# A change to a kernel

A Trainium2 kernel in raw Bass. Each change is traced through the code before it is run; then its result is given, and at the end why.

## The inputs

The reference program's inputs, by name, type and shape:

~~~text
x: float32 [128, 128, 128]
adj: float32 [128, 128, 128]
L0_gnn_W_rel: float32 [128, 128]
L0_gnn_b_rel: float32 [128]
L0_gnn_W_root: float32 [128, 128]
L0_gnn_ln_gamma: float32 [128]
L0_gnn_ln_beta: float32 [128]
L0_ffn_Wg: float32 [8, 128]
L0_ffn_bg: float32 [8]
L0_ffn_W1: float32 [8, 512, 128]
L0_ffn_b1: float32 [8, 512]
L0_ffn_W2: float32 [8, 128, 512]
L0_ffn_b2: float32 [8, 128]
~~~

## The kernel

This version passes the check below. Parts that the changes do not touch are left out, as marked.

~~~python
from contextlib import ExitStack
import concourse.bass as bass
from concourse import mybir
F32 = mybir.dt.float32
BF16 = mybir.dt.bfloat16
I32 = mybir.dt.int32
U32 = mybir.dt.uint32
ALU = mybir.AluOpType
ACT = mybir.ActivationFunctionType
X = mybir.AxisListType.X
EPS = 1e-5
def build_gnn_moe(nc, x, adj_t, w_rel, b_rel, w_root, gamma, beta, w_gate, b_gate, w1, b1, w2b, out):
    P = 128
    GROUPS, GB = x.shape[0], x.shape[2]
    GRAPHS = GROUPS * GB
    T = GRAPHS * P
    E = w_gate.shape[1]
    H = w1.shape[2]
    HC = H // P
    PAIR = [(a, b) for a in range(E) for b in range(a + 1, E)]
    PAIRS = len(PAIR)
    CAP = T + P
    ROWS = PAIRS * CAP + P
    TILES = T // P + PAIRS - 1
    HALVES = 2
    META_ID, META_GAP, META_FIRST, META_R, META_S = range(P, P + 5)
    ROW = P + 8
    RING = 8
    routed = nc.dram_tensor("routed_rows", [ROWS, ROW], F32).ap()
    w1_fold = nc.dram_tensor("w1_fold", [E, P, H], F32).ap()
    with ExitStack() as ctx:
        def sb(name, shape, dt=F32):
            return ctx.enter_context(nc.sbuf_tensor(name, shape, dt))
        def sem(name):
            return ctx.enter_context(nc.semaphore(name))
        bank = [ctx.enter_context(nc.psum_tensor(f"bank{i}", [P, 512], F32)) for i in range(8)]
# ... lines 37 to 70 left out
        adj_in = sb("adj_in", [P, 4, GB, P])
# ... lines 72 to 129 left out
        params_loaded = sem("params_loaded")
# ... lines 131 to 142 left out
        xstat_done = sem("xstat_done")
        ystat_done = sem("ystat_done")
        xmv_done = sem("xmv_done")
        ymv_done = sem("ymv_done")
        var_ready = sem("var_ready")
        root_ready = sem("root_ready")
        recip_done = sem("recip_done")
        scale_ready = sem("scale_ready")
        n_ready = sem("n_ready")
        xl_ready = sem("xl_ready")
# ... lines 153 to 157 left out
        x1_ready = sem("x1_ready")
# ... lines 159 to 212 left out
        N_PARAMS = 6
        SP_FILLS = 10
        N_CONST = 27
        N_CODES = PAIRS + 3 + (E - 2) + (E - 2) + 1
        def at_least(eng, s, value):
            if isinstance(value, int) and value <= 0:
                return
            eng.wait_ge(s, value)
        def apart(eng):
            eng.sem_inc(waits_passed, 1)
        ROUND = 8
        def num(t, c):
            return ROUND * t + c
        def uses(t, c, ring):
            return t * (ROUND // ring) + c // ring + 1
        def pipeline(eng, step, first_full, n, lag_end):
            rounds = (n - first_full) // ROUND
            for i in range(first_full):
                step(0, i)
            with eng.Fori(0, rounds) as t:
                for c in range(ROUND):
                    step(t, first_full + c)
            for i in range(first_full + ROUND * rounds, n + lag_end):
                step(0, i)
        def runs(t, c, lag, n):
            i = ROUND * t + c if isinstance(t, int) else None
            return i is None or 0 <= i - lag < n
        A_FULL, A_LAG = 5, 4
        def fold_of(t, c):
            return c if isinstance(t, int) and 0 <= c < E // 2 else None
        def run_a(eng, step):
            pipeline(eng, step, A_FULL, GROUPS - 2, 2 + A_LAG)
        B_FULL = 7
        def run_b(eng, step):
            pipeline(eng, step, B_FULL, TILES - 4, 5)
        block = ctx.enter_context(nc.Block())
        @block.sync
        def _(sp):
            def load_x(t, c):
                g, p = num(t, c), c % 4
                at_least(sp, xl_ready, g - 3)
                at_least(sp, n_ready, g - 3)
                sp.dma_start(x_in[:, p, :, :], x[g]).then_inc(x_loaded[p], 16)
            def load_adj(t, c):
                g, p = num(t, c), c % 4
                at_least(sp, conv_done, g - 3)
                sp.dma_start(adj_in[:, p, :, :], adj_t[g]).then_inc(adj_loaded[p], 16)
            load_x(0, 0)
            for dst, src in ((gamma_s[:, :], gamma), (beta_s[:, :], beta), (w_rel_s[:, :], w_rel),
                             (w_root_s[:, :], w_root), (w_gate_s[:, :], w_gate),
                             (b_gate_s[:, :], b_gate.partition_broadcast(P))):
                sp.dma_start(dst, src).then_inc(params_loaded, 16)
            sp.dma_start(b_rel_s[:, :], b_rel.partition_broadcast(P)).then_inc(bias_loaded, 16)
            load_adj(0, 0)
            load_x(0, 1)
            load_adj(0, 1)
            sp.wait_ge(pool_step, N_CONST)
            sp.dma_start(routed[PAIRS * CAP:ROWS, :], fill[:, :]).then_inc(fill_stored, 16)
            def load_w1(part):
                e = 2 * part
                sp.dma_start(w1_raw[:, e:e + 2, :], w1[e:e + 2].rearrange("e p h -> p e h")).then_inc(w1_raw_loaded[part], 16)
                if part == 0:
                    sp.dma_start(b1_s[0:1, :, :], b1.unsqueeze(0)).then_inc(w1_raw_loaded[part], 16)
            def store_w1(e):
                sp.wait_ge(fold_ready, e + 1)
                sp.dma_start(w1_fold[e], w1_new[:, e, :]).then_inc(fold_stored, 16)
            def step(t, c):
                if runs(t, c, -2, GROUPS):
                    load_x(t, c + 2)
                    load_adj(t, c + 2)
                if isinstance(t, int) and c < 2:
                    for part in ((0, 1), (2, 3))[c]:
                        load_w1(part)
                if isinstance(t, int) and c >= GROUPS:
                    for e in (2 * (c - GROUPS), 2 * (c - GROUPS) + 1):
                        store_w1(e)
            run_a(sp, step)
            BOUNDED = "the arithmetic of the table keeps each value in the bounds that the shapes give"
            def fill_ends(eng, which_engine, pairs):
                eng.wait_ge(ends_ready, 1)
                _, at = nc.values_load_multi_w_load_instructions(
                    ends[0:1, pairs], engines=[which_engine], min_val=0, max_val=ROWS - P,
                    skip_runtime_bounds_check_because=BOUNDED)
                for end in at:
                    eng.dma_start(routed[bass.ds(end, P), :], fill[:, :]).then_inc(fill_stored, 16)
            fill_ends(sp, mybir.EngineType.SP, slice(0, SP_FILLS))
            sp.wait_ge(entry_ready, 1)
            for lag, at, src in ((0, slice(0, 1), slice(0, 1)), (2, slice(1, 5), slice(1, 5)), (3, slice(5, 9), slice(1, 5))):
                sp.dma_start(table[0:1, lag:lag + HALVES * P, at], entry[:, :, src],
                             allow_slow_non_contiguous=True).then_inc(table_ready, 16)
            sp.wait_ge(fold_stored, 16 * E)
            sp.wait_ge(table_ready, 16 * 3)
            def read_table(t, c):
                s = num(t, c)
                at = slice(s + 4, s + 5) if isinstance(s, int) else bass.ds(s + 4, 1)
                _, (row, *experts) = nc.values_load_multi_w_load_instructions(
                    table[0:1, at, 0:9].rearrange("p a c -> p (a c)"), engines=[mybir.EngineType.SP], min_val=0,
                    max_val=ROWS - P, skip_runtime_bounds_check_because=BOUNDED)
                experts = [nc.s_assert_within(v, 0, 1 if k % 2 else E - 2, skip_runtime_bounds_check_because=BOUNDED)
                           for k, v in enumerate(experts)]
                return row, experts[0:4], experts[4:8]
            def load_rows(t, c, row):
                s, r = num(t, c), c % RING
                if not isinstance(s, int) or s >= RING:
                    sp.wait_ge(stored[r], 16 * (uses(t, c, RING) - 1))
                sp.dma_start(xin[:, r, :], routed[bass.ds(row, P), :]).then_inc(xin_loaded[r], 16)
            def load_w1a(t, c, a, new):
                s, p = num(t, c), c % 2
                at_least(sp, ha_done, s - 1)
                sp.dma_start(w1a[p][:, :], w1_fold[bass.ds(a, 1), :, :].rearrange("a p c -> p (a c)"),
                             cond=new).then_inc(w1a_loaded[p], 16)
            def load_w1b(t, c, b, new):
                s, p = num(t, c), c % 2
                at_least(sp, hb_done, s - 1)
                sp.dma_start(w1b[p][:, :], w1_fold[bass.ds(b + 1, 1), :, :].rearrange("a p c -> p (a c)"),
                             cond=new).then_inc(w1b_loaded[p], 16)
            def load_w2a(t, c, a, new):
                s, p = num(t, c), c % 2
                at_least(sp, ya_done, s - 1)
                at_least(sp, skip_ready, s - 1)
                sp.dma_start(w2a[p][:, :], w2b[bass.ds(a, 1), :, :].rearrange("a p c -> p (a c)"),
                             cond=new).then_inc(w2a_loaded[p], 16)
            def load_w2b(t, c, b, new):
                s, p = num(t, c), c % 2
                at_least(sp, yb_done, s - 1)
                at_least(sp, skip_ready, s - 1)
                sp.dma_start(w2b_s[p][:, :], w2b[bass.ds(b + 1, 1), :, :].rearrange("a p c -> p (a c)"),
                             cond=new).then_inc(w2b_loaded[p], 16)
            def step_b(t, c):
                if isinstance(t, int) and c + 1 >= TILES:
                    return
                row, (a, new_a, b, new_b), (a2, new_a2, b2, new_b2) = read_table(t, c)
                if runs(t, c, -4, TILES):
                    if isinstance(t, int) and c == -4:
                        rows_are_there()
# ... lines 348 to 355 left out
            def rows_are_there():
                sp.wait_ge(fill_stored, 16 * (PAIRS + 1))
                for r in range(RING):
                    sp.wait_ge(scattered[r], 16 * GB * (GROUPS // RING))
            for i in range(-4, 0):
                step_b(0, i)
# ... lines 362 to 365 left out
        def _(pool):
            made = [0]
            def make(ins):
                made[0] += 1
                ins.then_inc(pool_step, 1)
            def settle():
                pool.wait_ge(pool_step, made[0])
# ... lines 373 to 429 left out
            def new_ids(t, c):
                r = c % RING
                pool.wait_ge(scattered[r], 16 * GB * (uses(t, c, RING) - 1))
                apart(pool)
                ids = rows_s[:, r, :, META_ID].bitcast(I32)
                nc.gpsimd.tensor_scalar(ids, ids, RING * GB * P, None, ALU.add).then_inc(id_ready, 1)
            def scatter(t, c):
                g, r = num(t, c), c % RING
                pool.wait_ge(place_ready, g + 1)
                pool.wait_ge(id_ready, g + 1)
                apart(pool)
                for b in range(GB):
                    pool.indirect_dma_start(
                        out=routed, out_offset=bass.IndirectOffsetOnAxis(ap=place_i[:, r, b:b + 1], axis=0),
                        in_=rows_s[:, r, b, :], in_offset=None).then_inc(scattered[r], 16)
            def step(t, c):
                if runs(t, c, 4, GROUPS):
                    scatter(t, c - 4)
                if runs(t, c, RING - 3, GROUPS - RING):
                    new_ids(t, c + 3)
            run_a(pool, step)
            def step_b(t, c):
                if runs(t, c, 1, TILES):
                    s, r, q = num(t, c - 1), (c - 1) % RING, (c - 1) % 4
                    pool.wait_ge(y_ready, s + 1)
                    apart(pool)
                    pool.indirect_dma_start(
                        out=out, out_offset=bass.IndirectOffsetOnAxis(ap=xin[:, r, META_ID:META_ID + 1].bitcast(I32), axis=0),
                        in_=y_s[:, q, :], in_offset=None, bounds_check=T - 1, oob_is_err=False).then_inc(stored[r], 16)
            run_b(pool, step_b)
        @block.scalar
        def _(act):
            def roots(t, c, x_too, y_too):
                act.wait_ge(var_ready, num(t, c) + 2)
                at = slice(0, 3) if x_too and y_too else slice(0, 3, 2) if x_too else slice(1, 2)
                nc.scalar.activation(root[:, at, :], var[:, at, :], ACT.Sqrt).then_inc(root_ready, 1)
            def rel_out(t, c):
                g, p = num(t, c), c % 2
                act.wait_ge(rel_done, g + 1)
                at_least(act, conv_done, g - 1)
                nc.scalar.activation(rel_s[:, p, :, :], ps_rel[:, :].rearrange("p (b t) -> p b t", b=GB),
                                     ACT.Copy).then_inc(rel_ready, 1)
            def norm_x(t, c):
                g, p, q = num(t, c), c % 2, c % 4
                act.wait_ge(scale_ready, g + 1)
                act.wait_ge(x_loaded[q], 16 * uses(t, c, 4))
                at_least(act, nT_done, g - 1)
                for b in range(GB):
                    last = nc.scalar.activation(n_s[:, p, b, :], x_in[:, q, b, :], ACT.Identity,
                                                bias=coef[:, 1, 2, b:b + 1], scale=coef[:, 0, 2, b:b + 1])
                last.then_inc(n_ready, 1)
                at_least(act, x1_ready, g - 3)
                for b in range(GB):
                    last = nc.scalar.activation(xl_s[:, q, b, :], x_in[:, q, b, :], ACT.Identity,
                                                bias=coef[:, 1, 0, b:b + 1], scale=skip[:, b:b + 1])
                last.then_inc(xl_ready, 1)
            def x1T_out(t, c):
                g, p = num(t, c), c % 2
                act.wait_ge(x1T_done, g + 1)
                at_least(act, gate_done, g - 1)
                nc.scalar.activation(x1T[:, p, :, :], ps_x1T[:, :].rearrange("p (b t) -> p b t", b=GB),
                                     ACT.Copy).then_inc(x1T_ready, 1)
            def hT_out(t, c):
                g, p = num(t, c), c % 2
                act.wait_ge(nT_done, g + 1)
                at_least(act, conv_done, g - 1)
                nc.scalar.activation(hT[:, p, :, :], ps_nT[:, :].rearrange("p (b t) -> p b t", b=GB),
                                     ACT.Identity, bias=beta_s[:, 0:1], scale=gamma_s[:, 0:1]).then_inc(hT_ready, 1)
            def step(t, c):
                if runs(t, c, 1, GROUPS):
                    rel_out(t, c - 1)
                if runs(t, c, 0, GROUPS):
                    norm_x(t, c)
                if runs(t, c, 2, GROUPS):
                    x1T_out(t, c - 2)
                if runs(t, c, 0, GROUPS):
                    hT_out(t, c)
                x_too, y_too = runs(t, c, -1, GROUPS), runs(t, c, 2, GROUPS)
                if x_too or y_too:
                    roots(t, c, x_too, y_too)
            roots(0, -1, True, False)
            act.wait_ge(params_loaded, 16 * N_PARAMS)
            run_a(act, step)
            BOUNDED = "the arithmetic of the table keeps each value in the bounds that the shapes give"
            nc.scalar.activation(unused[:, :], forced[:, 0, 0:1], ACT.Exp)
            act.wait_ge(ends_ready, 1)
            _, list_ends = nc.values_load_multi_w_load_instructions(
                ends[0:1, SP_FILLS:PAIRS], engines=[mybir.EngineType.Activation], min_val=0, max_val=ROWS - P,
                skip_runtime_bounds_check_because=BOUNDED)
            for end in list_ends:
                act.dma_start(routed[bass.ds(end, P), :], fill[:, :]).then_inc(fill_stored, 16)
            def norm(t, c):
                s, r, p = num(t, c), c % RING, c % 2
                act.wait_ge(xin_loaded[r], 16 * uses(t, c, RING))
                at_least(act, xT_done, s - 1)
                nc.scalar.activation(yn[:, p, :], xin[:, r, 0:P], ACT.Identity,
                                     bias=xin[:, r, META_S:META_S + 1], scale=xin[:, r, META_R:META_R + 1]).then_inc(yn_ready, 1)
            def exps(t, c):
                s, q = num(t, c), c % 4
                act.wait_ge(gaps_ready, s + 1)
                at_least(act, weight_ready, s - 3)
                nc.scalar.activation(powers[:, q, :], gaps[:, q, :], ACT.Exp).then_inc(powers_ready, 1)
            def relu_a(t, c):
                s, p = num(t, c), c % 2
                act.wait_ge(ha_done, s + 1)
                at_least(act, ya_done, s - 1)
                nc.scalar.activation(h_a[:, p, :], ps_ha[p][:, :], ACT.Relu).then_inc(ha_ready, 1)
            def xT_out(t, c):
                s, p = num(t, c), c % 2
                act.wait_ge(xT_done, s + 1)
                at_least(act, hb_done, s - 1)
                nc.scalar.activation(xT[:, p, :], ps_xT[p][:, 0:P], ACT.Copy, bias=1.0).then_inc(xT_ready, 1)
            def step_b(t, c):
                if runs(t, c, -2, TILES):
                    norm(t, c + 2)
                if runs(t, c, -1, TILES):
                    exps(t, c + 1)
                if runs(t, c, 0, TILES):
                    relu_a(t, c)
                if runs(t, c, -1, TILES):
                    xT_out(t, c + 1)
            for s in range(2):
                norm(0, s)
            exps(0, 0)
            xT_out(0, 0)
            run_b(act, step_b)
        @block.vector
        def _(dve):
            steps = [0]
            def link(ins):
                steps[0] += 1
                ins.then_inc(dve_step, 1)
                dve.wait_ge(dve_step, steps[0])
            def x_stats(t, c, some):
                q = c % 4
                dve.wait_ge(x_loaded[q], 16 * uses(t, c, 4))
                for b in some:
                    last = nc.vector.bn_stats(xstat[:, b, :], x_in[:, q, b, :])
                if GB - 1 in some:
                    last.then_inc(xstat_done, 1)
            def x_aggr(t, c):
                dve.wait_ge(xstat_done, num(t, c) + 1)
                apart(dve)
                for b in range(GB):
                    last = nc.vector.bn_aggr(mv[:, 0, b, :], xstat[:, b, :])
                last.then_inc(xmv_done, 1)
            def y_stats(t, c):
                r = c % RING
                dve.wait_ge(x1_ready, num(t, c) + 1)
                for b in range(GB):
                    last = nc.vector.bn_stats(ystat[:, b, :], rows_s[:, r, b, 0:P])
                last.then_inc(ystat_done, 1)
            def y_aggr(t, c):
                dve.wait_ge(ystat_done, num(t, c) + 1)
                apart(dve)
                for b in range(GB):
                    last = nc.vector.bn_aggr(mv[:, 1, b, :], ystat[:, b, :])
                last.then_inc(ymv_done, 1)
            def vars_(t, c, x_too, y_too):
                i = num(t, c)
                if x_too:
                    dve.wait_ge(xmv_done, i + 2)
                if y_too:
                    dve.wait_ge(ymv_done, i - 1)
                at_least(dve, root_ready, i + 1)
                if x_too:
                    last = nc.vector.tensor_scalar(var[:, 2, :], mv[:, 0, :, 1], 1.0 + EPS, EPS * EPS, ALU.mult, ALU.add)
                at = slice(0 if x_too else 1, 2 if y_too else 1)
                nc.vector.tensor_scalar(var[:, at, :], mv[:, at, :, 1], EPS, None, ALU.add).then_inc(var_ready, 1)
            def recip(t, c, x_too, y_too):
                i = num(t, c)
                dve.wait_ge(root_ready, i + 1)
                if x_too:
                    at_least(dve, n_ready, i)
                    at_least(dve, xl_ready, i)
                at = slice(0, 3) if x_too and y_too else slice(0, 3, 2) if x_too else slice(1, 2)
                nc.vector.reciprocal(coef[:, 0, at, :], root[:, at, :]).then_inc(recip_done, 1)
            def shifts(t, c, x_too, y_too):
                dve.wait_ge(recip_done, num(t, c) + 1)
                at = slice(0 if x_too else 1, 2 if y_too else 1)
                last = nc.vector.scalar_tensor_tensor(out=coef[:, 1, at, :], in0=mv[:, at, :, 0], scalar=-1.0, in1=coef[:, 0, at, :],
                                                      op0=ALU.mult, op1=ALU.mult)
                if x_too:
                    nc.vector.tensor_scalar(skip[:, :], coef[:, 0, 0, :], 1.0, None, ALU.add)
                    last = nc.vector.scalar_tensor_tensor(out=coef[:, 1, 2, :], in0=mv[:, 0, :, 0], scalar=-1.0, in1=coef[:, 0, 2, :],
                                                          op0=ALU.mult, op1=ALU.mult)
                last.then_inc(scale_ready, 1)
            def x1(t, c):
                g, p, q, r = num(t, c), c % 2, c % 4, c % RING
                dve.wait_ge(conv_done, g + 1)
                dve.wait_ge(xl_ready, g + 1)
                dve.wait_ge(id_ready, g + 1)
                nc.vector.scalar_tensor_tensor(out=rows_s[:, r, :, 0:P], in0=ps_conv[p][:, :].rearrange("p (b t) -> p b t", b=GB),
                                               scalar=0.0, in1=xl_s[:, q, :, :], op0=ALU.max, op1=ALU.add).then_inc(x1_ready, 1)
            def score_mul(t, c):
                i = num(t, c)
                dve.wait_ge(gate_done, i - 2)
                nc.vector.tensor_tensor(score_m[:, :, :], ps_gate[:, 0:GB * E].rearrange("p (b e) -> p b e", b=GB),
                                        coef[:, 0, 1, :].unsqueeze(2).to_broadcast([P, GB, E]), ALU.mult).then_inc(scored, 1)
            def score_add(t, c):
                dve.wait_ge(scored, num(t, c) - 2)
                nc.vector.tensor_tensor(score[:, :, :], score_m[:, :, :], b_gate_s[:, :].unsqueeze(1).to_broadcast([P, GB, E]),
                                        ALU.add).then_inc(score_ready, 1)
            def meta_norm(t, c):
                i, r = num(t, c), (c - 3) % RING
                dve.wait_ge(scale_ready, i + 1)
                nc.vector.tensor_copy(rows_s[:, r, :, META_R:META_S + 1], coef[:, :, 1, :].rearrange("p k b -> p b k"))
            def top(t, c):
                dve.wait_ge(score_ready, num(t, c) + 1)
                apart(dve)
                for b in range(GB):
                    last = nc.vector.max(top8[:, b, :], score[:, b, :])
                last.then_inc(top_ready, 1)
            def find(t, c):
                dve.wait_ge(top_ready, num(t, c) + 1)
                apart(dve)
                for b in range(GB):
                    last = nc.vector.max_index(which[:, b, :], top8[:, b, :], score[:, b, :])
                last.then_inc(which_ready, 1)
            def meta_gate(t, c):
                r = c % RING
                nc.vector.tensor_tensor(rows_s[:, r, :, META_GAP], top8[:, :, 1], top8[:, :, 0], ALU.subtract)
                dve.wait_ge(which_ready, num(t, c) + 1)
                nc.vector.tensor_tensor(bits[:, :, :], one_i[:, :, :], which[:, :, 0:2], ALU.logical_shift_left).then_inc(bits_ready, 1)
                nc.vector.tensor_tensor(rows_s[:, r, :, META_FIRST], which[:, :, 0], which[:, :, 1], ALU.is_gt)
            def codes(t, c):
                dve.wait_ge(bits_ready, num(t, c) + 1)
                nc.vector.tensor_tensor(code[:, :], bits[:, :, 0], bits[:, :, 1], ALU.add).then_inc(code_ready, 1)
            def buckets(t, c):
                g, q = num(t, c), c % 4
                dve.wait_ge(code_ready, g + 1)
                if isinstance(t, int) and g == 0:
                    dve.wait_ge(codes_ready, N_CODES)
                at_least(dve, rank_done, g - 2)
                nc.vector.tensor_tensor(hot[:, q, :, :], code[:, :].unsqueeze(2).to_broadcast([P, GB, PAIRS]),
                                        codes_f[:, :].unsqueeze(1).to_broadcast([P, GB, PAIRS]), ALU.is_equal).then_inc(hot_ready, 1)
            def place(t, c):
                g, q = num(t, c), c % 4
                dve.wait_ge(rank_done, g + 1)
                nc.vector.tensor_tensor(placed[:, :, :], hot[:, q, :, :], ps_rank[:, 0:GB * PAIRS].rearrange("p (b e) -> p b e", b=GB),
                                        ALU.mult).then_inc(placed_ready, 1)
            def place_int(t, c):
                g, r = num(t, c), c % RING
                dve.wait_ge(placed_ready, g + 1)
                with nc.allow_low_precision(reason="one term of each sum is a row's number, the others are zero"):
                    nc.vector.tensor_reduce(place_i[:, r, :], placed[:, :, :], X, ALU.add).then_inc(place_ready, 1)
            def fold_add(e):
                dve.wait_ge(fold_done, e + 1)
                nc.vector.tensor_tensor(w1_new[:, e, :], w1_raw[:, e, :], ps_fold[:, :], ALU.add).then_inc(fold_ready, 1)
            x_stats(0, 0, range(GB))
            x_aggr(0, 0)
            vars_(0, -1, True, False)
            dve.wait_ge(bias_loaded, 16)
            link(nc.vector.tensor_copy(b_part[:, 0, :], b_rel_s[:, :]))
            link(nc.vector.tensor_tensor(b_rest[:, 0, :], b_rel_s[:, :], b_part[:, 0, :], ALU.subtract))
            link(nc.vector.tensor_copy(b_part[:, 1, :], b_rest[:, 0, :]))
            link(nc.vector.tensor_tensor(b_rest[:, 1, :], b_rest[:, 0, :], b_part[:, 1, :], ALU.subtract))
            nc.vector.tensor_copy(b_part[:, 2, :], b_rest[:, 1, :]).then_inc(split_ready, 1)
            def step(t, c):
                def now(part, lag):
                    if runs(t, c, lag, GROUPS):
                        part(t, c - lag)
                x_too, y_too = runs(t, c, 0, GROUPS), runs(t, c, 3, GROUPS)
                if x_too or y_too:
                    recip(t, c, x_too, y_too)
                if runs(t, c, -1, GROUPS):
                    x_stats(t, c + 1, range(0, 1))
                if x_too or y_too:
                    shifts(t, c, x_too, y_too)
                if y_too:
                    score_mul(t, c)
                if runs(t, c, -1, GROUPS):
                    x_stats(t, c + 1, range(1, GB))
                if y_too:
                    score_add(t, c)
                if isinstance(t, int) and fold_of(t, c - 1) is not None:
                    fold_add(2 * fold_of(t, c - 1) + 1)
                if isinstance(t, int) and c == 0:
                    dve.wait_ge(rows_picked, 3)
                    link(nc.vector.tensor_tensor(b_sum[:, :], b_row[:, 0, :], b_row[:, 1, :], ALU.add))
                    link(nc.vector.tensor_tensor(b_sum[:, :], b_sum[:, :], b_row[:, 2, :], ALU.add))
                    nc.vector.tensor_copy(b_rel3[:, :, :], b_sum[:, :].unsqueeze(1).to_broadcast([P, GB, P])).then_inc(bias_ready, 1)
                    dve.wait_ge(gate_mean_done, 1)
                    nc.vector.tensor_tensor(w_gate_c[:, :], w_gate_s[:, :], ps_gate[:, 0:E], ALU.add).then_inc(gate_w_ready, 1)
                now(x1, 2)
                if y_too:
                    meta_norm(t, c)
                now(top, 3)
                now(y_stats, 2)
                now(place, 4)
                if runs(t, c, -1, GROUPS):
                    x_aggr(t, c + 1)
                now(find, 3)
                now(place_int, 4)
                now(y_aggr, 2)
                now(meta_gate, 3)
                x_next, y_now = runs(t, c, -1, GROUPS), runs(t, c, 2, GROUPS)
                if x_next or y_now:
                    vars_(t, c, x_next, y_now)
                now(codes, 3)
                if fold_of(t, c) is not None:
                    fold_add(2 * fold_of(t, c))
                now(buckets, 3)
            run_a(dve, step)
            dve.wait_ge(lengths_done, 1)
            nc.vector.tensor_copy(ends[:, :], ps_rank[:, 0:PAIRS]).then_inc(ends_ready, 1)
            link(nc.vector.scalar_tensor_tensor(out=length_i[:, :], in0=ps_rank[:, 0:PAIRS], scalar=float(P - 1), in1=base_f[:, :],
                                                op0=ALU.add, op1=ALU.subtract))
            link(nc.vector.tensor_scalar(tiles_i[:, :], length_i[:, :], 7, None, ALU.logical_shift_right))
            nc.vector.tensor_copy(tiles_bf[:, :], tiles_i[:, :]).then_inc(tiles_ready, 1)
            dve.wait_ge(tilesT_done, 1)
# ... lines 741 to 758 left out
            def gap_own(t, c):
                s, r, q = num(t, c), c % RING, c % 4
                dve.wait_ge(xin_loaded[r], 16 * uses(t, c, RING))
                at_least(dve, powers_ready, s - 3)
                nc.vector.tensor_tensor(gaps[:, q, 0:1], xin[:, r, META_GAP:META_GAP + 1], xin[:, r, META_FIRST:META_FIRST + 1],
                                        ALU.mult).then_inc(gap_first, 1)
            def gap_other(t, c):
                s, r, q = num(t, c), c % RING, c % 4
                dve.wait_ge(gap_first, s + 1)
                nc.vector.tensor_tensor(gaps[:, q, 1:2], xin[:, r, META_GAP:META_GAP + 1], gaps[:, q, 0:1],
                                        ALU.subtract).then_inc(gaps_ready, 1)
            def weigh_sum(t, c):
                s, q = num(t, c), c % 4
                dve.wait_ge(powers_ready, s + 1)
                nc.vector.tensor_tensor(denom[:, :], powers[:, q, 0:1], powers[:, q, 1:2], ALU.add).then_inc(denom_ready, 1)
            def weigh_over(t, c):
                dve.wait_ge(denom_ready, num(t, c) + 1)
                nc.vector.reciprocal(inverse[:, :], denom[:, :]).then_inc(inverse_ready, 1)
            def weigh(t, c):
                s, q = num(t, c), c % 4
                dve.wait_ge(inverse_ready, s + 1)
                nc.vector.tensor_scalar(weight[:, q, :], powers[:, q, :], inverse[:, 0:1], None, ALU.mult).then_inc(weight_ready, 1)
            def add_a(t, c):
                s, p, r, q = num(t, c), c % 2, c % RING, c % 4
                dve.wait_ge(weight_ready, s + 1)
                dve.wait_ge(w2a_loaded[p], 16 * uses(t, c, 2))
                nc.vector.scalar_tensor_tensor(out=skip_a[:, :], in0=w2a[p][:, H:H + P], scalar=weight[:, q, 0:1], in1=xin[:, r, 0:P],
                                               op0=ALU.mult, op1=ALU.add).then_inc(skip_a_ready, 1)
            def add_b(t, c):
                s, p, q = num(t, c), c % 2, c % 4
                dve.wait_ge(skip_a_ready, s + 1)
                dve.wait_ge(w2b_loaded[p], 16 * uses(t, c, 2))
                nc.vector.scalar_tensor_tensor(out=skip_ab[:, :], in0=w2b_s[p][:, H:H + P], scalar=weight[:, q, 1:2], in1=skip_a[:, :],
                                               op0=ALU.mult, op1=ALU.add).then_inc(skip_ready, 1)
            def join_a(t, c):
                s, p, q = num(t, c), c % 2, c % 4
                dve.wait_ge(yb_done, s + 1)
                dve.wait_ge(skip_ready, s + 1)
                nc.vector.scalar_tensor_tensor(out=half_y[:, :], in0=ps_y[p][:, 0:P], scalar=weight[:, q, 0:1], in1=skip_ab[:, :],
                                               op0=ALU.mult, op1=ALU.add).then_inc(half_ready, 1)
            def join_b(t, c):
                s, p, r, q = num(t, c), c % 2, c % RING, c % 4
                dve.wait_ge(half_ready, s + 1)
                if isinstance(s, int):
                    if s >= 4:
                        dve.wait_ge(stored[(s - 4) % RING], 16 * uses(0, s - 4, RING))
                else:
                    dve.wait_ge(stored[(c - 4) % RING], 16 * uses(t, c - 4, RING))
                nc.vector.scalar_tensor_tensor(out=y_s[:, q, :], in0=ps_y[p][:, P:2 * P], scalar=weight[:, q, 1:2], in1=half_y[:, :],
                                               op0=ALU.mult, op1=ALU.add).then_inc(y_ready, 1)
            def relu_b(t, c):
                s, p = num(t, c), c % 2
                dve.wait_ge(hb_done, s + 1)
                at_least(dve, yb_done, s - 1)
                nc.vector.tensor_scalar(h_b[:, p, :], ps_hb[p][:, :], 0.0, None, ALU.max).then_inc(hb_ready, 1)
            def step_b(t, c):
                def now(part, lag):
                    if runs(t, c, lag, TILES):
                        part(t, c - lag)
# ... lines 818 to 831 left out
        def _(pe):
            def blk(bank_, b):
                return bank_[:, b * P:(b + 1) * P]
            def pairs(b):
                return ps_rank[:, b * PAIRS:(b + 1) * PAIRS]
            ranks = ps_rank[:, 0:GB * PAIRS]
            def rank_after(t, c):
                g, q = num(t, c), c % 4
                pe.wait_ge(placed_ready, g + 1)
                for b in range(GB - 1):
                    nc.tensor.matmul(ps_rank[:, 0:(b + 1) * PAIRS].rearrange("p (b e) -> p b e", e=PAIRS), ones_bf[:, :],
                                     hot[:, q, b + 1, :].unsqueeze(1).to_broadcast([P, b + 1, PAIRS]), start=False, stop=False, skip_group_check=True)
                return nc.tensor.matmul(ranks, after_bf[:, :], hot[:, q, :, :], start=False, stop=True, skip_group_check=True)
            def rank(t, c):
                g, q = num(t, c), c % 4
                pe.wait_ge(hot_ready, g + 1)
                for b in range(GB - 1):
                    nc.tensor.matmul(ps_rank[:, (b + 1) * PAIRS:GB * PAIRS].rearrange("p (b e) -> p b e", e=PAIRS), ones_bf[:, :],
                                     hot[:, q, b, :].unsqueeze(1).to_broadcast([P, GB - 1 - b, PAIRS]), start=False, stop=False, skip_group_check=True)
                nc.tensor.matmul(ranks, before_bf[:, :], hot[:, q, :, :], start=False, stop=True, skip_group_check=True).then_inc(rank_done, 1)
            def conv(t, c):
                g, p, q = num(t, c), c % 2, c % 4
                pe.wait_ge(rel_ready, g + 1)
                pe.wait_ge(adj_loaded[q], 16 * uses(t, c, 4))
                for b in range(GB):
                    last = nc.tensor.matmul(blk(ps_conv[p], b), adj_in[:, q, b, :], rel_s[:, p, b, :], start=False, stop=b == GB - 1)
                last.then_inc(conv_done, 1)
            def turn_x1(t, c):
                g, r = num(t, c), c % RING
                pe.wait_ge(x1_ready, g + 1)
                at_least(pe, x1T_ready, g)
                for b in range(GB):
                    last = nc.tensor.transpose(blk(ps_x1T, b), rows_s[:, r, b, 0:P], ident[:, :])
                last.then_inc(x1T_done, 1)
            def turn_n(t, c):
                g, p = num(t, c), c % 2
                pe.wait_ge(n_ready, g + 1)
                at_least(pe, hT_ready, g)
                for b in range(GB):
                    last = nc.tensor.transpose(blk(ps_nT, b), n_s[:, p, b, :], ident[:, :])
                last.then_inc(nT_done, 1)
            def rel_root(t, c):
# ... lines 874 to 876 left out
                for b in range(GB):
                    last = nc.tensor.matmul(blk(ps_rel, b), hT[:, p, b, :], w_rel_s[:, :], start=True, stop=True)
                last.then_inc(rel_done, 1)
                at_least(pe, x1_ready, g - 1)
                if isinstance(t, int) and c == 0:
                    pe.wait_ge(bias_ready, 1)
                nc.tensor.matmul(ps_conv[p][:, :], ones_bf[:, :], b_rel3[:, :, :].rearrange("p b t -> p (b t)"), start=True, stop=False)
                for b in range(GB):
                    nc.tensor.matmul(blk(ps_conv[p], b), hT[:, p, b, :], w_root_s[:, :], start=False, stop=False)
            def gate(t, c):
                g, p = num(t, c), c % 2
                pe.wait_ge(x1T_ready, g + 1)
                at_least(pe, scored, g)
                if isinstance(t, int) and c == 0:
                    pe.wait_ge(gate_w_ready, 1)
                for b in range(GB):
                    last = nc.tensor.matmul(ps_gate[:, b * E:(b + 1) * E], x1T[:, p, b, :], w_gate_c[:, :], start=True, stop=True)
                last.then_inc(gate_done, 1)
            def fold(e):
                if e % 2 == 0:
                    pe.wait_ge(w1_raw_loaded[e // 2], 32 if e == 0 else 16)
                at_least(pe, fold_ready, e)
                nc.tensor.matmul(ps_fold[:, :], negmean[:, :], w1_raw[:, e, :], start=True, stop=False)
                nc.tensor.matmul(ps_fold[:, :], mean_row[0:1, :], b1_s[0:1, e, :], start=False, stop=True).then_inc(fold_done, 1)
            def step(t, c):
                def now(part, lag):
                    if runs(t, c, lag, GROUPS):
                        part(t, c - lag)
                now(conv, 1)
                now(rank_after, 5)
                now(rank, 4)
                now(turn_x1, 2)
                now(turn_n, 0)
                if fold_of(t, c) is not None:
                    fold(2 * fold_of(t, c))
                now(rel_root, 0)
                now(gate, 2)
                if fold_of(t, c) is not None:
                    fold(2 * fold_of(t, c) + 1)
            pe.wait_ge(pool_step, N_CONST)
            pe.wait_ge(params_loaded, 16 * N_PARAMS)
            nc.tensor.matmul(ps_gate[:, 0:E], negmean[:, :], w_gate_s[:, :], start=True, stop=True).then_inc(gate_mean_done, 1)
            for k in range(2):
                nc.tensor.matmul(ranks.rearrange("p (b e) -> p b e", e=PAIRS), ones_bf[:, :],
                                 base_bf[:, k, :].unsqueeze(1).to_broadcast([P, GB, PAIRS]), start=k == 0, stop=k == 1)
            run_a(pe, step)
            rank_after(0, GROUPS - 1).then_inc(lengths_done, 1)
            pe.wait_ge(tiles_ready, 1)
            pe.wait_ge(fold_ready, E)
            nc.tensor.matmul(ps_spare[0:PAIRS, 0:P], tiles_bf[:, :], first_bf[:, :], start=True, stop=True).then_inc(tilesT_done, 1)
            pe.wait_ge(tilesT_ready, 1)
            nc.tensor.matmul(ps_nT[:, 0:2 * PAIRS], tilesT_bf[:, :], tri_eye[:, :, :].rearrange("p a e -> p (a e)"),
                             start=True, stop=True).then_inc(upto_done, 1)
            def turn(t, c):
                s, p = num(t, c), c % 2
                pe.wait_ge(yn_ready, s + 1)
                at_least(pe, xT_ready, s - 1)
                nc.tensor.transpose(ps_xT[p][:, 0:P], yn[:, p, :], ident[:, :]).then_inc(xT_done, 1)
            def first_a(t, c):
                s, p = num(t, c), c % 2
                pe.wait_ge(xT_ready, s + 1)
                pe.wait_ge(w1a_loaded[p], 16 * uses(t, c, 2))
                at_least(pe, ha_ready, s - 1)
                for k in range(HC):
                    last = nc.tensor.matmul(blk(ps_ha[p], k), w1a[p][:, k * P:(k + 1) * P], xT[:, p, :], start=True, stop=True)
                last.then_inc(ha_done, 1)
            def first_b(t, c):
                s, p = num(t, c), c % 2
                pe.wait_ge(w1b_loaded[p], 16 * uses(t, c, 2))
                at_least(pe, hb_ready, s - 1)
                for k in range(HC):
                    last = nc.tensor.matmul(blk(ps_hb[p], k), w1b[p][:, k * P:(k + 1) * P], xT[:, p, :], start=True, stop=True)
                last.then_inc(hb_done, 1)
            def second_a(t, c):
                s, p = num(t, c), c % 2
                pe.wait_ge(ha_ready, s + 1)
                pe.wait_ge(w2a_loaded[p], 16 * uses(t, c, 2))
                at_least(pe, y_ready, s - 1)
                for k in range(HC):
                    last = nc.tensor.matmul(ps_y[p][:, 0:P], h_a[:, p, k * P:(k + 1) * P], w2a[p][:, k * P:(k + 1) * P],
                                            start=k == 0, stop=k == HC - 1)
                last.then_inc(ya_done, 1)
            def second_b(t, c):
                s, p = num(t, c), c % 2
                pe.wait_ge(hb_ready, s + 1)
                pe.wait_ge(w2b_loaded[p], 16 * uses(t, c, 2))
                for k in range(HC):
                    last = nc.tensor.matmul(ps_y[p][:, P:2 * P], h_b[:, p, k * P:(k + 1) * P], w2b_s[p][:, k * P:(k + 1) * P],
                                            start=k == 0, stop=k == HC - 1)
                last.then_inc(yb_done, 1)
            def step_b(t, c):
                def now(part, lag):
                    if runs(t, c, lag, TILES):
                        part(t, c - lag)
                now(first_a, 0)
                now(second_b, 1)
                now(turn, -1)
                now(first_b, 0)
                now(second_a, 0)
            turn(0, 0)
            run_b(pe, step_b)
def kernel(x, adj, L0_gnn_W_rel, L0_gnn_b_rel, L0_gnn_W_root, L0_gnn_ln_gamma, L0_gnn_ln_beta,
# ... lines 979 to 1004 left out
    for name, a in laid.items():
        a = np.ascontiguousarray(a)
        arrays[f"in_{name}"] = a
        args.append(nc.dram_tensor(f"in_{name}", a.shape, mybir.dt.from_np(a.dtype), kind="ExternalInput").ap())
    out = nc.dram_tensor("out_rows", [graphs * nodes, d], F32, kind="ExternalOutput").ap()
# ... lines 1010 to 1013 left out
~~~

## The check

Each version is built for the chip and then run in the instruction-level simulator with its race detector on. The run must end, and the outputs must be finite and agree with the reference within bounds. A version can fail by a data race, a semaphore race, a deadlock, NaN or inf, wrong values, a read of memory that it has not written, or a refusal by the build. The simulator fills memory that was never written with NaN and refuses most reads of bytes that still belong to an earlier tile.

## Change 1, to the kernel above

~~~diff
--- before.py
+++ after.py
@@ -241,7 +241,8 @@
         def fold_of(t, c):
             return c if isinstance(t, int) and 0 <= c < E // 2 else None
         def run_a(eng, step):
-            pipeline(eng, step, A_FULL, GROUPS - 2, 2 + A_LAG)
+            step(0, -1)
+            pipeline(eng, step, A_FULL, GROUPS - 3, 3 + A_LAG)
         B_FULL = 7
         def run_b(eng, step):
             pipeline(eng, step, B_FULL, TILES - 4, 5)
@@ -277,11 +278,12 @@
                 sp.wait_ge(fold_ready, e + 1)
                 sp.dma_start(w1_fold[e], w1_new[:, e, :]).then_inc(fold_stored, 16)
             def step(t, c):
+                if runs(t, c, -3, GROUPS):
+                    load_x(t, c + 3)
                 if runs(t, c, -2, GROUPS):
-                    load_x(t, c + 2)
                     load_adj(t, c + 2)
-                if isinstance(t, int) and c < 2:
-                    for part in ((0, 1), (2, 3))[c]:
+                if isinstance(t, int) and c < 1:
+                    for part in ((0, 1), (2, 3))[c + 1]:
                         load_w1(part)
                 if isinstance(t, int) and c >= GROUPS:
                     for e in (2 * (c - GROUPS), 2 * (c - GROUPS) + 1):
@@ -460,7 +462,7 @@
         @block.scalar
         def _(act):
             def roots(t, c, x_too, y_too):
-                act.wait_ge(var_ready, num(t, c) + 2)
+                act.wait_ge(var_ready, num(t, c) + 3)
                 at = slice(0, 3) if x_too and y_too else slice(0, 3, 2) if x_too else slice(1, 2)
                 nc.scalar.activation(root[:, at, :], var[:, at, :], ACT.Sqrt).then_inc(root_ready, 1)
             def rel_out(t, c):
@@ -478,7 +480,9 @@
                     last = nc.scalar.activation(n_s[:, p, b, :], x_in[:, q, b, :], ACT.Identity,
                                                 bias=coef[:, 1, 2, b:b + 1], scale=coef[:, 0, 2, b:b + 1])
                 last.then_inc(n_ready, 1)
-                at_least(act, x1_ready, g - 3)
+            def skip_x(t, c):
+                q = c % 4
+                at_least(act, x1_ready, num(t, c) - 3)
                 for b in range(GB):
                     last = nc.scalar.activation(xl_s[:, q, b, :], x_in[:, q, b, :], ACT.Identity,
                                                 bias=coef[:, 1, 0, b:b + 1], scale=skip[:, b:b + 1])
@@ -499,16 +503,19 @@
                 if runs(t, c, 1, GROUPS):
                     rel_out(t, c - 1)
                 if runs(t, c, 0, GROUPS):
-                    norm_x(t, c)
+                    if isinstance(t, int) and c == 0:
+                        act.wait_ge(params_loaded, 16 * N_PARAMS)
+                    hT_out(t, c)
+                if runs(t, c, -1, GROUPS):
+                    norm_x(t, c + 1)
                 if runs(t, c, 2, GROUPS):
                     x1T_out(t, c - 2)
-                if runs(t, c, 0, GROUPS):
-                    hT_out(t, c)
-                x_too, y_too = runs(t, c, -1, GROUPS), runs(t, c, 2, GROUPS)
+                if runs(t, c, -1, GROUPS):
+                    skip_x(t, c + 1)
+                x_too, y_too = runs(t, c, -2, GROUPS), runs(t, c, 2, GROUPS)
                 if x_too or y_too:
                     roots(t, c, x_too, y_too)
-            roots(0, -1, True, False)
-            act.wait_ge(params_loaded, 16 * N_PARAMS)
+            roots(0, -2, True, False)
             run_a(act, step)
             BOUNDED = "the arithmetic of the table keeps each value in the bounds that the shapes give"
             nc.scalar.activation(unused[:, :], forced[:, 0, 0:1], ACT.Exp)
@@ -560,13 +567,12 @@
                 steps[0] += 1
                 ins.then_inc(dve_step, 1)
                 dve.wait_ge(dve_step, steps[0])
-            def x_stats(t, c, some):
+            def x_stats(t, c):
                 q = c % 4
                 dve.wait_ge(x_loaded[q], 16 * uses(t, c, 4))
-                for b in some:
+                for b in range(GB):
                     last = nc.vector.bn_stats(xstat[:, b, :], x_in[:, q, b, :])
-                if GB - 1 in some:
-                    last.then_inc(xstat_done, 1)
+                last.then_inc(xstat_done, 1)
             def x_aggr(t, c):
                 dve.wait_ge(xstat_done, num(t, c) + 1)
                 apart(dve)
@@ -588,24 +594,24 @@
             def vars_(t, c, x_too, y_too):
                 i = num(t, c)
                 if x_too:
-                    dve.wait_ge(xmv_done, i + 2)
+                    dve.wait_ge(xmv_done, i + 3)
                 if y_too:
                     dve.wait_ge(ymv_done, i - 1)
-                at_least(dve, root_ready, i + 1)
+                at_least(dve, root_ready, i + 2)
                 if x_too:
                     last = nc.vector.tensor_scalar(var[:, 2, :], mv[:, 0, :, 1], 1.0 + EPS, EPS * EPS, ALU.mult, ALU.add)
                 at = slice(0 if x_too else 1, 2 if y_too else 1)
                 nc.vector.tensor_scalar(var[:, at, :], mv[:, at, :, 1], EPS, None, ALU.add).then_inc(var_ready, 1)
             def recip(t, c, x_too, y_too):
                 i = num(t, c)
-                dve.wait_ge(root_ready, i + 1)
+                dve.wait_ge(root_ready, i + 2)
                 if x_too:
-                    at_least(dve, n_ready, i)
-                    at_least(dve, xl_ready, i)
+                    at_least(dve, n_ready, i + 1)
+                    at_least(dve, xl_ready, i + 1)
                 at = slice(0, 3) if x_too and y_too else slice(0, 3, 2) if x_too else slice(1, 2)
                 nc.vector.reciprocal(coef[:, 0, at, :], root[:, at, :]).then_inc(recip_done, 1)
             def shifts(t, c, x_too, y_too):
-                dve.wait_ge(recip_done, num(t, c) + 1)
+                dve.wait_ge(recip_done, num(t, c) + 2)
                 at = slice(0 if x_too else 1, 2 if y_too else 1)
                 last = nc.vector.scalar_tensor_tensor(out=coef[:, 1, at, :], in0=mv[:, at, :, 0], scalar=-1.0, in1=coef[:, 0, at, :],
                                                       op0=ALU.mult, op1=ALU.mult)
@@ -632,7 +638,7 @@
                                         ALU.add).then_inc(score_ready, 1)
             def meta_norm(t, c):
                 i, r = num(t, c), (c - 3) % RING
-                dve.wait_ge(scale_ready, i + 1)
+                dve.wait_ge(scale_ready, i + 2)
                 nc.vector.tensor_copy(rows_s[:, r, :, META_R:META_S + 1], coef[:, :, 1, :].rearrange("p k b -> p b k"))
             def top(t, c):
                 dve.wait_ge(score_ready, num(t, c) + 1)
@@ -676,9 +682,9 @@
             def fold_add(e):
                 dve.wait_ge(fold_done, e + 1)
                 nc.vector.tensor_tensor(w1_new[:, e, :], w1_raw[:, e, :], ps_fold[:, :], ALU.add).then_inc(fold_ready, 1)
-            x_stats(0, 0, range(GB))
+            x_stats(0, 0)
             x_aggr(0, 0)
-            vars_(0, -1, True, False)
+            vars_(0, -2, True, False)
             dve.wait_ge(bias_loaded, 16)
             link(nc.vector.tensor_copy(b_part[:, 0, :], b_rel_s[:, :]))
             link(nc.vector.tensor_tensor(b_rest[:, 0, :], b_rel_s[:, :], b_part[:, 0, :], ALU.subtract))
@@ -689,21 +695,16 @@
                 def now(part, lag):
                     if runs(t, c, lag, GROUPS):
                         part(t, c - lag)
-                x_too, y_too = runs(t, c, 0, GROUPS), runs(t, c, 3, GROUPS)
+                x_too, y_too = runs(t, c, -1, GROUPS), runs(t, c, 3, GROUPS)
+                x_next, y_now = runs(t, c, -2, GROUPS), runs(t, c, 2, GROUPS)
+                now(x_stats, -2)
                 if x_too or y_too:
                     recip(t, c, x_too, y_too)
-                if runs(t, c, -1, GROUPS):
-                    x_stats(t, c + 1, range(0, 1))
+                now(x1, 2)
                 if x_too or y_too:
                     shifts(t, c, x_too, y_too)
                 if y_too:
                     score_mul(t, c)
-                if runs(t, c, -1, GROUPS):
-                    x_stats(t, c + 1, range(1, GB))
-                if y_too:
-                    score_add(t, c)
-                if isinstance(t, int) and fold_of(t, c - 1) is not None:
-                    fold_add(2 * fold_of(t, c - 1) + 1)
                 if isinstance(t, int) and c == 0:
                     dve.wait_ge(rows_picked, 3)
                     link(nc.vector.tensor_tensor(b_sum[:, :], b_row[:, 0, :], b_row[:, 1, :], ALU.add))
@@ -711,21 +712,21 @@
                     nc.vector.tensor_copy(b_rel3[:, :, :], b_sum[:, :].unsqueeze(1).to_broadcast([P, GB, P])).then_inc(bias_ready, 1)
                     dve.wait_ge(gate_mean_done, 1)
                     nc.vector.tensor_tensor(w_gate_c[:, :], w_gate_s[:, :], ps_gate[:, 0:E], ALU.add).then_inc(gate_w_ready, 1)
-                now(x1, 2)
+                now(y_stats, 2)
                 if y_too:
+                    score_add(t, c)
                     meta_norm(t, c)
+                if isinstance(t, int) and fold_of(t, c - 1) is not None:
+                    fold_add(2 * fold_of(t, c - 1) + 1)
+                now(x_aggr, -2)
                 now(top, 3)
-                now(y_stats, 2)
+                now(y_aggr, 2)
+                now(find, 3)
                 now(place, 4)
-                if runs(t, c, -1, GROUPS):
-                    x_aggr(t, c + 1)
-                now(find, 3)
-                now(place_int, 4)
-                now(y_aggr, 2)
-                now(meta_gate, 3)
-                x_next, y_now = runs(t, c, -1, GROUPS), runs(t, c, 2, GROUPS)
                 if x_next or y_now:
                     vars_(t, c, x_next, y_now)
+                now(meta_gate, 3)
+                now(place_int, 4)
                 now(codes, 3)
                 if fold_of(t, c) is not None:
                     fold_add(2 * fold_of(t, c))
@@ -902,11 +903,11 @@
                 def now(part, lag):
                     if runs(t, c, lag, GROUPS):
                         part(t, c - lag)
+                now(turn_n, 0)
                 now(conv, 1)
                 now(rank_after, 5)
                 now(rank, 4)
                 now(turn_x1, 2)
-                now(turn_n, 0)
                 if fold_of(t, c) is not None:
                     fold(2 * fold_of(t, c))
                 now(rel_root, 0)
~~~

### Trace

1. The hunks, in order.
- `run_a`: adds `step(0, -1)` on every engine; the pipeline arguments become `GROUPS - 3` and `3 + A_LAG`.
- sync `step`: `load_x` at distance 3, `load_adj` still at 2, `load_w1` at c = -1 and 0. Touches `x_in`, `adj_in`, `x_loaded[p]`, `adj_loaded[p]`, `w1_raw`.
- scalar: `roots` waits `var_ready` one higher; `norm_x` splits, giving `skip_x`; both run one step earlier. `hT_out` moves ahead of `norm_x` and `x1T_out`, and the params wait moves into step 0. Touches `n_s`, `xl_s`, `hT`, `root`.
- vector helpers: `x_stats` becomes whole; `vars_`, `recip`, `shifts` and `meta_norm` counts rise by one. Touches `xstat`, `mv`, `var`, `coef`, `skip`.
- vector prologue and `step`: `vars_(0, -2)`, then a reordered body.
- tensor `step`: `turn_n` moves ahead of `conv`. Touches `ps_nT`.

2. Loop bounds. `scattered[r], 16 * GB * (GROUPS // RING)` shows GROUPS in eights. With GROUPS = 32, rounds = (29 - 5) // 8 = 3. Steps -1, 0..4, loop 5..28, tail 29..35. The old end was 30 + 6 = 36, exclusive; the new end is 29 + 7 = 36. The last looped step is 28 = GROUPS - 4, so its `load_x` takes group 31. The range is right.

3. Which x loads are issued? The prologue issues `load_x(0, 0)` and `load_x(0, 1)`. In `step(0, -1)`, `runs(0, -1, -3, GROUPS)` gives i - lag = 2, so `load_x(0, 2)` follows. Step 0 loads group 3 and step 1 loads group 4 after `xl_ready` >= 1 and `n_ready` >= 1. Each group is loaded once, and slot 0 is free by then.

4. Which adjacency loads are issued? The prologue still has `load_adj(0, 0)`, `load_x(0, 1)`, `load_adj(0, 1)`. The new call evaluates `runs(0, -1, -2, GROUPS)`: i = -1, i - lag = 1, which is inside 0..GROUPS. So `load_adj(t, c + 2)` is `load_adj(0, 1)` again. Step 0 then loads group 2, step 1 group 3. Group 1 is therefore loaded twice into `adj_in[:, 1, :, :]`, each time with `.then_inc(adj_loaded[1], 16)`.

5. Does anything order the two copies? In the helper, `at_least(sp, conv_done, g - 3)` has value -2 and returns without a wait. Between the calls sit `sp.wait_ge(pool_step, N_CONST)`, the fill store and `load_x(0, 2)`, whose own waits have value -1. None of them waits on `adj_loaded[1]`. The Trainium skill's DMA page says that two DMAs on one queue or engine are not ordered in their writes, and that only the full completion semaphore orders them. Two writes to the same bytes of `adj_in` slot 1 stand unordered. Their data is the same, `adj_t[1]`, which does not supply an order.

6. What does the reader see? `conv` for group 1 has p = 1, q = 1 and waits `adj_loaded[1]` >= 16 * uses(0, 1, 4) = 16 * 1. With two copies the semaphore reaches 32.

7. What follows in a later trip? Group 5 uses slot 1: `load_adj(0, 5)` issues in step 3 after `conv_done` >= 2. `conv` of group 5 waits 16 * uses(0, 5, 4) = 32, which groups 1 and 1-again already give. Every later slot 1 wait is one load short.

8. Do the statistics counts hold? `vars_(0, -2)` needs `xmv_done` >= 1 and gives `var_ready` 1; `roots(0, -2)` waits 1 and gives `root_ready` 1. At c = -1: `x_stats` takes group 1, `recip` waits `root_ready` >= 1, `shifts` waits `recip_done` >= 1 and gives `scale_ready` 1. `norm_x(0)` waits 1. `x_aggr` takes group 1, `vars_` waits `xmv_done` >= 2 and `root_ready` >= 1, and `roots(-1)` waits `var_ready` >= 2. At a middle step 6, `recip` waits `root_ready` 8, supplied by `roots(5)`, and `norm_x(7)` waits `scale_ready` 8, supplied by `shifts(6)`. The counts agree through the last y steps, since x_too or y_too holds on each.

9. Could `coef` or `skip` be overwritten while ScalarE reads? `recip` at step c replaces group c's x values with group c+1's and waits `n_ready` >= c + 1 and `xl_ready` >= c + 1, which cover groups 0..c. `skip` is written afterwards in `shifts`, behind the same waits. `mv[:, 0]` for group c+2 is written by `x_aggr` after `shifts` in the same queue, which page and code treat as strict FIFO, with an `xstat_done` wait between. `skip_x` keeps the slot of `xl_s` with `x1_ready` >= g - 3 and follows `norm_x` of its group, which carries the `scale_ready` and `x_loaded` waits.

10. Is there a cycle among engines? PE step c: `turn_n(c)` needs `n_ready` c+1 from ScalarE step c-1, and `hT_ready` c from step c-1. `conv(c-1)` needs `rel_out(c-1)`, first in ScalarE step c, whose `rel_done` comes from PE step c-1. `hT_out(c)` then needs `turn_n(c)`. `norm_x(c+1)` needs `shifts(c)`, which sits behind `x1(c-2)`, needing `conv_done` c-1 from PE step c-1. `x1T_out(c-2)` needs `turn_x1(c-2)`, after `x1(c-2)`. All chains lead backward. Lines 874 to 876 of `rel_root` are left out and are not relied upon.

11. Remaining c = -1 effects. Pool's `scatter` gives -5 and `new_ids` -6, so neither runs. `fold_of` rejects -1 and -2. `load_w1` indexes `[c + 1]`, 0 then 1, so all four parts load once. The params wait precedes `hT_out(0)`, the first ScalarE use of `gamma_s` and `beta_s`.

12. Weighing. The shifted statistics pipeline is consistent. The added step repeats the prologue's group 1 adjacency load on every schedule. The first meeting is the second DMA's unordered write over `adj_in[:, 1]` near the start. The forecast is a data race, with a semaphore race as the nearest alternative label.

Verdict before the run: it fails with a data race (chance of passing: 4 in 100).

### Result

The version failed with a data race.

~~~text
RaceCondition: Single-core race (core 0)
WRITE(adj_in) without proper synchronization with prior op WRITE(adj_in) that updates adj_loaded1 to 16, but this WRITE only waited on adj_loaded1 >= 0. Both are SDMA packets (numbered per (queue, engine) ring, over the whole run, in the order their producers registered them): prior is packets on HWDGE queue of SP (qSPDynamicHW) engines 0,1,2,3,4,5,6,7,8,9,10,11,12,13,14,15 (#10 on engine 0); current is packets on HWDGE queue of SP (qSPDynamicHW) engines 0,1,2,3,4,5,6,7,8,9,10,11,12,13,14,15 (#13 on engine 0): same ring (engine 0), but no packet from #10 up to (not including) #13 carries DMB o [cut]
Prior Instruction I-62 :  SP DMACopy out=[dt.float32@adj_in_set+512:[[2048, 128], [1, 512]]] in=[dt.float32@in_adj_set+65536:[[512, 128], [1, 512]]] queue=qSPDynamicHW mode=Copy oob_is_err=True cce_op=AluOpType.bypass single_packet=False ant_dge_precooked=True  update:S[adj_loaded1]+=16
Current Instruction I-66 :  SP DMACopy out=[dt.float32@adj_in_set+512:[[2048, 128], [1, 512]]] in=[dt.float32@in_adj_set+65536:[[512, 128], [1, 512]]] queue=qSPDynamicHW mode=Copy oob_is_err=True cce_op=AluOpType.bypass single_packet=False ant_dge_precooked=True  update:S[adj_loaded1]+=16
~~~

## Trying a fix

Steps 4 and 5 found it: prior I-62 is the prologue's `load_adj(0, 1)`, current I-66 the copy in `step(0, -1)`, which waited only on `adj_loaded1 >= 0`. The repair must issue group 1 once; dropping the prologue's call keeps the regular step intact. The message is cut after "DMB o".

~~~diff
--- before.py
+++ after.py
@@ -267,5 +267,4 @@
             load_adj(0, 0)
             load_x(0, 1)
-            load_adj(0, 1)
             sp.wait_ge(pool_step, N_CONST)
             sp.dma_start(routed[PAIRS * CAP:ROWS, :], fill[:, :]).then_inc(fill_stored, 16)
~~~

Group 1's adjacency is now loaded only in `step(0, -1)`, so `adj_loaded[1]` gains 16 per group and the waits of 16 and 32 in `conv` count their own loads. The copy now follows the `pool_step` wait, on which no printed line makes a cycle. The shifted counts of ScalarE and VectorE agree when traced; a fault in them, hidden so far, or in the left-out lines is the remaining risk, and a small one. Chance of passing: 91 in 100.

The patched version failed with a data race.

~~~text
RaceCondition: Single-core race (core 0)
WRITE(mv) without proper synchronization with prior op READ(mv) which is DVE instruction #23, but this WRITE is only synchronized with DVE instructions through #20.
Prior Instruction I-3282 : DVE TensorScalarPtr out=[dt.float32@coef_set+20:[[24, 128], [1, 4]]] in=[dt.float32@mv_set:[[16, 128], [2, 4]], -1, dt.float32@coef_set+8:[[24, 128], [1, 4]]] op0=AluOpType.mult reverse0=False op1=AluOpType.mult reverse1=False apply_transpose=False is_tensor_scalar_addr=False is_scalar_tensor_tensor=True is_tensor_tensor_scan=False negate_second_output=False  update:S[scale_ready]++1
Current Instruction I-3285 : DVE BNStatsAggregate out=[dt.float32@mv_set:[[16, 128], [1, 2]]] in=[dt.float32@xstat_set:[[24, 128], [1, 6]]] 
~~~

### A second try, on top of the first

The first fault is gone, and another that it hid now shows. In `step(0, -1)`, DVE's #20 is `recip`, and #21 to #23 are the three instructions of `shifts`; #23 is prior I-3282, which reads `mv` and raises `scale_ready` to 1. Current I-3285 is the first `bn_aggr` of `x_aggr(0, 1)`. It waited on `xstat_done`, but change 1 put the whole `x_stats` before `recip`, so that wait no longer covers `shifts`; `recip_done` reaches only #20. Before the change, later `bn_stats` instructions followed `shifts`. Steps 1 and 2 lack the wait too; from step 3 `meta_norm` waits on `scale_ready`. `x_aggr` needs that wait itself: for group g it follows `shifts(g - 2)`, whose count is g, so `at_least(dve, scale_ready, num(t, c))` serves every step, and group 0 waits on nothing.

~~~diff
--- before.py
+++ after.py
@@ -575,4 +575,5 @@
             def x_aggr(t, c):
                 dve.wait_ge(xstat_done, num(t, c) + 1)
+                at_least(dve, scale_ready, num(t, c))
                 apart(dve)
                 for b in range(GB):
~~~

The wait holds each `bn_aggr` into `mv` behind the `shifts` that read it. `shifts` stands earlier in the same queue with no cross-engine wait added, so no cycle arises, and group 0 takes the early return. The reused tiles `xstat`, `coef`, `score`, `which` and `placed` are covered by self waits or by `root_ready`, which follows `var_ready`. The remaining risk is a hazard in the left-out lines or in the reordered tail. Chance of passing: 87 in 100.

The patched version passed the check.

The pass confirms both edits together. They cure both faults. Group 1's adjacency load now starts only after the `pool_step` wait, an early overlap given up, and the new wait repeats order that `link` and `meta_norm` give at step 0 and from step 3. "holds each `bn_aggr` into `mv`" is too wide: in the last steps `x_aggr` no longer runs and `y_aggr` still does, and there other waits, such as the one in `meta_norm`, cover the read in `shifts`. The patched version was not run on a chip.

## Why change 1 failed

The rule that decides the first fault is in the message and in the Trainium skill's DMA page: a shared ring does not order two DMAs' writes; the full completion semaphore does. Before the change the first step was c = 0, which began at group 2, so the prologue's load was the only one.

The second fault has its rule in the first try's message: in this check, queue order alone does not put a vector write after an earlier vector read of the same bytes. A wait between them must count an increment of that read's instruction, or one that is ordered after that instruction, on this engine or another. Whether a chip would let this write overtake the read was not run.

The two adjacency writes carry equal bytes, so their overlap alone would hardly damage data on a chip. The surplus 16 leaves the count one load ahead: `conv` of group 5 waits for 32, already supplied by the two group 1 loads.

The trace in hindsight. The forecast was right. Step 4 decided it, and step 5 gave the missing order. Steps 6 and 7 recount correctly (16, then 32); the patched version has no surplus, since each group's adjacency is loaded once.

Step 9 is false in what it rests on "with an `xstat_done` wait between", namely that the write to `mv[:, 0]` is ordered. The wait stands there, but `now(x_stats, -2)` is issued before `recip` and `shifts`, so its increment shows nothing about `shifts` having read `mv`. From c = 3 the `scale_ready` wait in `meta_norm` comes between; for c = -1, 1 and 2 no printed wait covers the read, while at c = 0 the waits of `link` count vector instructions issued after `shifts`. The step leaned on FIFO order alone, and the first try's run shows that the check refuses this at c = -1. Step 12 carries the error on in "The shifted statistics pipeline is consistent": its counts agree, but its reuse of `mv` is not ordered.

To carry over. When a software pipeline gains an earlier step, evaluate every `runs` guard at the new index and compare the loads it issues with those the prologue already issues, counting semaphore increments per slot. When producers are reordered, check which instruction's increment a kept wait really counts.
